# A change to a kernel

A Trainium2 kernel in raw Bass. Each change is traced through the code before it is run; then its result is given, and at the end why.

## The inputs

The reference program's inputs, by name, type and shape:

~~~text
x: float32 [32, 128, 2048]
cond_128: float32 [32, 128]
fside_S_0: float32 [128]
L0_cond_W0: float32 [128, 128]
L0_cond_b0: float32 [128]
L0_cond_W1: float32 [128, 128]
L0_cond_b1: float32 [128]
L0_cond_W2: float32 [128, 8]
L0_cond_b2: float32 [8]
L0_cond_weight: float32 [8, 128, 128, 1]
L0_cond_bias_k: float32 [8, 128]
L0_ffn_W: float32 [2048, 2048]
L0_ffn_bias: float32 [2048]
L0_ffn_A: float32 [16, 16, 2048]
L0_ffn_Bf: float32 [16, 2048, 16]
L0_ffn_coeffs: float32 [16]
L0_ffn_scales: float32 [16]
L1_cond_weight: float32 [128, 32, 9]
L1_cond_c_weight: float32 [128, 128]
L1_ffn_up: float32 [16, 128, 512]
L1_ffn_down: float32 [16, 512, 128]
L1_ffn_perm: int32 [2048]
~~~

## The kernel

This version passes the check below. Parts that the changes do not touch are left out, as marked.

~~~python
import concourse.bass as bass
from concourse import mybir
from contextlib import ExitStack
F32 = mybir.dt.float32
F32R = mybir.dt.float32r
I32 = mybir.dt.int32
ALU = mybir.AluOpType
ACT = mybir.ActivationFunctionType
AX = mybir.AxisListType
P = 128
NB, C, L = 32, 128, 2048
DC = L // P
HALF = L // 2
# ... lines 14 to 16 left out
G, GC, TAPS, S = 4, 32, 9, 4
Q = L // S
H, M = 16, 512
# ... lines 20 to 22 left out
SB = RB // C
LEAD = 20
def wait(eng, sem, value):
    if isinstance(value, int) and value <= 0:
        return
    eng.wait_ge(sem, value)
def fp32(ap):
    return ap.bitcast(F32)
QUADS = 32
FINAL = QUADS // 2
EARLY = 16
# ... lines 34 to 47 stand in the diff
    def __init__(self, nc, ctx):
# ... lines 49 to 52 left out
        self.kern = sb("kern", [P, L])
        self.u_s = sb("u_s", [P, L + 4])
        self.x1_s = sb("x1_s", [P, 2, HALF])
        self.cbias = sb("cbias", [P, G, NB])
        self.w_hi = [sb(f"w_hi{k}", [P, 4, 512], F32R) for k in range(7)]
        self.w_lo = [sb(f"w_lo{k}", [P, 4, 512], F32R) for k in range(7)]
        self.res_out = [sem(f"res_out{m}") for m in range(4)]
        self.cw_in, self.pad_ready = sem("cw_in"), sem("pad_ready")
        self.w_in = [sem(f"w_in{j}") for j in range(4)]
        self.wsplit_hi, self.wsplit_lo = sem("wsplit_hi"), sem("wsplit_lo")
# ... lines 63 to 76 left out
def moves(place, before=TILES):
    return sum(2 - resident(t) for t in range(before) if room(t) == place)
def sweep(q):
    return q // 8
def batch(q, j):
    return 4 * (q % 8) + j
def mix_slot(n):
    return ITEMS * (n // 8) + MIX_SLOT[n % 8]
def mixed_at(q, t):
    return [n for n in range(8 * FINAL, 8 * QUADS) if mix_slot(n) == ITEMS * q + t]
def biased_at(q, t, delay):
    return [n for n in range(8 * FINAL) if ITEMS * (n // 8) + BIAS_SLOT[n % 8] + delay == ITEMS * q + t]
def place_of(n):
    q, i = divmod(n, 8)
    if q < FINAL:
        return batch(q, i // 2), HALVES[sweep(q)][0], i % 2
    blk, p = PIECES[i]
    return batch(q, 2 * p + blk // 2), HALVES[sweep(q)][0], blk % 2
def layer0_block(nc, sh, x, x_t, cond_w, bias_k, cond_t, w0, b0, w1, b1, w2, b2, w_t, bias, lora_a, lora_b, coeffs, scales,
                 conv_w, ctx_w, fside, ident, up, down, aggw_d, weff_d, t_d, xb_d, x1_d):
    with ExitStack() as ctx:
# ... lines 98 to 101 left out
        kern = sh.kern
        tw_hi, tw_lo = sh.w_hi, sh.w_lo
# ... lines 104 to 129 left out
        ps_v = ctx.enter_context(nc.psum_tensor("ps_v", [P, 2, HALF], F32))
# ... lines 131 to 138 left out
        ps_w = [ps_v[:, n // 2, n % 2 * 512:(n % 2 + 1) * 512] for n in range(4)]
# ... lines 140 to 142 left out
        bias_s = rs_s = x_n2[:, 0, :]
        res = [sh.u_s[:, 1028:1540], sh.u_s[:, 1540:2052], x_n2[:, 1, 0:512], x_n2[:, 1, 512:1024]]
# ... lines 145 to 149 left out
                     raw[2 * p + 1][:, 0:512], raw[2 * p + 1][:, 512:1024], raw[2 * p][:, 512:1024]] for p in range(2)]
# ... lines 151 to 157 stand in the diff
        wt_moved = [sem(f"wt_moved{j}") for j in range(10)]
# ... lines 159 to 163 left out
        t_ready, twhi_ready, twlo_ready = sem("t_ready"), sem("twhi_ready"), sem("twlo_ready")
        raw_in = [sem(f"raw_in{j}") for j in range(4)]
        agg_in, agghi_ready, agglo_ready = sem("agg_in"), sem("agghi_ready"), sem("agglo_ready")
        bias_in, sums_ready, rs_mm, rs_ready = sem("bias_in"), sem("sums_ready"), sem("rs_mm"), sem("rs_ready")
        res_in, res_set, e_ready, mixed = [sem(f"res_in{m}") for m in range(4)], sem("res_set"), sem("e_ready"), sem("mixed")
        vhi_ready, vlo_ready, mix_mm = sem("vhi_ready"), sem("vlo_ready"), sem("mix_mm")
        s_ready, hi_ready, lo_ready, item_mm = sem("s_ready"), sem("hi_ready"), sem("lo_ready"), sem("item_mm")
# ... lines 171 to 174 left out
        mix_in, mix_out = sem("mix_in"), sem("mix_out")
        ctx_in, cw_zero, ctx_mm, ctx_read = sem("ctx_in"), sem("cw_zero"), sem("ctx_mm"), sem("ctx_read")
# ... lines 177 to 179 left out
        def room_free(eng, place, before=TILES):
# ... lines 181 to 187 left out
        def freed_chunks(q, t):
            n = 2 * (ITEMS * (q - QUADS + 1) + t - 6)
            return range(n, n + 2) if 0 <= n < EARLY else ()
        def piece(d, n):
            b, half, sub = place_of(n)
            return d[b, :, 2 * half + sub, :]
        def half_sum(q, p, blk):
            n = 8 * q + PIECES.index((blk, p))
            b, half = batch(q, 2 * p + blk // 2), HALVES[sweep(q)][0]
# ... lines 197 to 202 left out
        def mixes(q):
            return ((q % 8 - 1, 0), (q % 8 - 1, 1)) if 1 <= q % 8 <= 4 and q < 24 else ()
        def mix_count(q):
            return 8 * sweep(q) + 2 * (q % 8 - 1)
        def product_from(q, t, n):
            g = ITEMS * q + t + n
            return divmod(g, ITEMS) if 0 <= g < LAST else None
# ... lines 210 to 216 left out
        def sum_piece(eng, engine, q, c):
            n = mix_count(q) + c
            half = HALVES[sweep(q) + 1][0]
            total = sums[half].rearrange("p (b n) -> p b n", b=2)[:, :, c * 256:(c + 1) * 256]
            top, low = mix[:, 0:2, :], mix[:, 2:4, :]
            if q == 1:
                engine.tensor_tensor(total, top, low, ALU.add).then_inc(sums_ready, 1)
            else:
                eng.wait_ge(sums_ready, sums_count(n - 1))
                engine.tensor_tensor(total, total, top, ALU.add).then_inc(sums_ready, 1)
                eng.wait_ge(sums_ready, sums_count(n) - 1)
                engine.tensor_tensor(total, total, low, ALU.add).then_inc(sums_ready, 1)
        @block.sync
        def _(sp):
# ... lines 231 to 265 left out
            def load_r(q, p, blk):
                v_room_free(sp, q, p, blk)
                sp.dma_start(r_s[p][blk], half_sum(q, p, blk)).then_inc(r_in[p][blk], 16)
            def load_mix(q, i, c):
                oh, dh = HALVES[sweep(q) + 1]
                n = mix_count(q) + c
                if n == 0:
                    for place in range(10):
                        sp.wait_ge(wt_moved[place], 16 * moves(place))
                    for j in range(2):
                        sp.wait_ge(aggw_out[j], 16 * 4)
                wait(sp, mix_out, 16 * n)
                for e in range(2):
# ... lines 279 to 284 stand in the diff
                    load_a(0)
# ... lines 286 to 298 left out
            def slot(q, t):
                if q == 8 and t == 3:
# ... lines 301 to 322 stand in the diff
                            sp.wait_ge(sh.res_out[m], 16 * 2 * 25)
# ... lines 324 to 331 stand in the diff
                c, j = t // 2, t // 2 % 2
                half = t % 2
                pe.wait_ge(alo_ready, c + 1)
                wait(pe, tile_sum, t - 1)
                for kc in range(KC):
                    if t < 2:
                        pe.wait_ge(blo_ready, 2 * half + kc + 1)
                    for w, b in ((a_hi, b_hi), (a_hi, b_lo), (a_lo, b_hi)):
                        for n in range(2):
                            at = half * HALF + n * 512
# ... lines 342 to 346 left out
            def mix_experts(half):
                for c in range(4):
                    wait(pe, aggw_ready, 4 * (half - 1) + c + 1)
                    here = slice(32 * c, 32 * (c + 1))
                    nc.tensor.matmul(ps_w[c], bd[here].rearrange("p b g -> p (b g)"),
                                     experts[here, half * 512:(half + 1) * 512], start=True, stop=True).then_inc(aggw_mm, 1)
# ... lines 353 to 373 left out
            def mix_v(n):
                i = n - 8 * FINAL
                blk, p = PIECES[n % 8]
                j = 2 * p + blk // 2
                pe.wait_ge(vlo_ready, i + 1)
                wait(pe, mixed, i - 3)
                if n % 8 == 0:
# ... lines 381 to 387 stand in the diff
                                          stop=(a is agg_lo))
                mm.then_inc(mix_mm, 1)
# ... lines 390 to 396 stand in the diff
                mm.then_inc(rs_mm, 1)
            for t in range(TILES):
# ... lines 399 to 402 left out
                elif t == 1:
# ... lines 404 to 409 left out
                elif t == 4:
# ... lines 411 to 414 left out
                elif t == 6:
                    pe.wait_ge(sm_step, 8)
                    nc.tensor.matmul(ps_b, bk_s[:], bd[0:K, :, 0], start=True, stop=True).then_inc(mlp_mm, 1)
# ... lines 418 to 433 stand in the diff
                                                  ctx_w_s[:, g * GC:(g + 1) * GC], ctx_c_s, start=True, stop=True)
                    mm.then_inc(ctx_mm, 1)
                for n in mixed_at(q, t):
# ... lines 437 to 443 left out
        def v_ready(eng, n):
            q = n // 8
            blk, p = PIECES[n % 8]
# ... lines 447 to 451 left out
        def _(act):
# ... lines 453 to 480 left out
            def split(q, t):
                g, k, p = ITEMS * q + t, t // 2, t % 2
                source_ready(act, q, k, p)
                wait(act, item_mm, g - RING + 1)
                if 0 < g < RING:
                    act.wait_ge(tile_mm, TILES)
                nc.scalar.activation(ring_hi[g % RING][:].rearrange("p a n -> p (a n)"), ring_raw[p][k],
                                     ACT.Copy).then_inc(hi_ready, 1)
# ... lines 489 to 512 left out
            def store_mixed(n):
                act.wait_ge(aggw_mm, n + 1)
                wait(act, aggw_out[n % 2], 16 * (n // 2))
                nc.scalar.activation(aggw_stage[n % 2], ps_w[n % 4], ACT.Copy).then_inc(aggw_ready, 1)
                act.wait_ge(aggw_ready, n + 1)
                at = n % 4 * HALF + n // 4 * 512
                act.dma_start(aggw_d[:, at:at + 512], aggw_stage[n % 2]).then_inc(aggw_out[n % 2], 16)
            def store_r(q, p, blk):
                v_ready(act, 8 * q + PIECES.index((blk, p)))
                act.dma_start(half_sum(q, p, blk), r_s[p][blk]).then_inc(r_out[p][blk], 16)
            def split_agg(q):
                act.wait_ge(agg_in, 64 * (q - FINAL + 1))
                wait(act, mix_mm, 8 * (q - FINAL))
                nc.scalar.activation(agg_hi[:], agg[:], ACT.Copy).then_inc(agghi_ready, 1)
            def split_v(n):
                i = n - 8 * FINAL
                blk, p = PIECES[n % 8]
                v_ready(act, n)
                wait(act, mix_mm, i - 1)
                nc.scalar.activation(v_hi[n % 2][:], r_s[p][blk], ACT.Copy).then_inc(vhi_ready, 1)
# ... lines 533 to 536 left out
            def take_rows(half):
                act.wait_ge(rs_mm, half + 1)
                if half == 0:
                    act.wait_ge(res_set, 8 * FINAL)
                else:
                    act.wait_ge(e_ready, 64)
                nc.scalar.activation(rs_s, ps_v[:, 0, :], ACT.Copy).then_inc(rs_ready, 1)
            def add_bias_of_mix(n):
                b, half, sub = place_of(n)
                act.wait_ge(rs_ready, half + 1)
                act.wait_ge(res_set, n - 1)
                if n == 8 * FINAL:
                    act.wait_ge(mlp_act, 4)
                if n == 8 * 24:
                    act.wait_ge(mix_out, 16 * 24)
                nc.scalar.activation(e_room(n), rs_s[:, sub * 512:(sub + 1) * 512], ACT.Identity,
                                     scale=aggb_s[:, b:b + 1]).then_inc(e_ready, 1)
            def store_res(n):
                if n < 8 * FINAL:
                    act.wait_ge(res_set, n + 1)
                else:
                    act.wait_ge(mixed, n - 8 * FINAL + 1)
                act.dma_start(piece(xb_d if n < 8 * FINAL else x1_d, n), res[n % 4]).then_inc(sh.res_out[n % 4], 16)
            def load_tw(n, k):
# ... lines 561 to 568 left out
                act.dma_start(fp32(tw_lo[k][:]), src).then_inc(tw_in[k % 2], 16)
            def split_tw(n, k):
                act.wait_ge(tw_in[k % 2], 16 * ((3 if k % 2 else 4) * (n - 1) + k // 2 + 1))
                nc.scalar.activation(tw_hi[k][:], fp32(tw_lo[k][:]), ACT.Copy).then_inc(twhi_ready, 1)
            def split_early(n):
                act.wait_ge(sh.w_in[n % 4], 16 * (n // 4 + 1))
                act.wait_ge(item_mm, ITEMS * (QUADS - 1) + 2 * (n // 4) + 2)
                nc.scalar.activation(tw_hi[n // 4][:, n % 4, :], w_stage[n % 5], ACT.Copy).then_inc(sh.wsplit_hi, 1)
            def store_mix(q, i, c):
# ... lines 578 to 616 stand in the diff
            for dst, src in ((b0_s, b0.rearrange("(p a) -> p a", a=1)), (w1_s, w1), (b1_s, b1.rearrange("(p a) -> p a", a=1)),
                             (w2_s, w2), (b2_s, b2.rearrange("(a k) -> a k", a=1).to_broadcast([NB, K])), (bk_s, bias_k)):
                pool.dma_start(dst[:], src).then_inc(mlp_in, 16)
            pool.dma_start(id_s[:], ident[0:NB, 0:NB]).then_inc(const_in, 16)
# ... lines 621 to 623 left out
            def make_t(i):
# ... lines 625 to 627 left out
                if i == 0:
                    nc.gpsimd.tensor_tensor(sums[0], b1, b2, ALU.add).then_inc(sums_ready, 1)
# ... lines 630 to 645 left out
            def sum1(q, p):
# ... lines 647 to 651 left out
                nc.gpsimd.tensor_tensor(s1[:, p, :], a21, a22, ALU.add).then_inc(s_ready, 1)
            def sum3(q, p):
# ... lines 654 to 656 left out
                nc.gpsimd.tensor_tensor(a21, a11, a21, ALU.subtract).then_inc(s_ready, 1)
            def sum2(q, p):
                a11 = raw[2 * p][:, 0:512]
                pool.wait_ge(s_ready, 8 * q + 2 + p + 1)
                pool.wait_ge(lo_ready, ITEMS * q + p + 1)
                nc.gpsimd.tensor_tensor(a11, s1[:, p, :], a11, ALU.subtract).then_inc(s_ready, 1)
            def sum4(q, p):
                a12, s2 = raw[2 * p][:, 512:1024], raw[2 * p][:, 0:512]
# ... lines 665 to 675 stand in the diff
                pool.wait_ge(e_ready, n - 8 * FINAL + 1)
                nc.gpsimd.tensor_tensor(res[n % 4], res[n % 4], e, ALU.add).then_inc(res_set, 1)
# ... lines 678 to 685 stand in the diff
                pool.wait_ge(t_ready, 16 + 4 * n + 1)
                nc.gpsimd.tensor_tensor(b12, b22, b12, ALU.subtract).then_inc(t_ready, 1)
                pool.wait_ge(t_ready, 16 + 4 * n + 2)
                nc.gpsimd.tensor_tensor(b22, b22, b11, ALU.subtract).then_inc(t_ready, 1)
                pool.wait_ge(t_ready, 16 + 4 * n + 3)
                nc.gpsimd.tensor_tensor(b21, b21, b22, ALU.subtract).then_inc(t_ready, 1)
# ... lines 692 to 697 stand in the diff
                    for r in range(S):
                        pool.dma_start(fs_s[r * GC:(r + 1) * GC, :], fside).then_inc(ctx_in, 16)
                    pool.wait_ge(cw_zero, 1)
                    nc.gpsimd.memset(sh.u_s[:, 0:1], 0.0).then_inc(sh.pad_ready, 1)
                    nc.gpsimd.memset(sh.u_s[:, Q + 1:Q + 3], 0.0).then_inc(sh.pad_ready, 1)
                    nc.gpsimd.memset(sh.u_s[:, 2 * Q + 3:2 * Q + 4], 0.0).then_inc(sh.pad_ready, 1)
                    return
                s = part - 1
                for tau in (-1, 0, 1):
# ... lines 707 to 709 left out
                    dst = kern[s * GC:(s + 1) * GC, 0:CW].rearrange("p (g m) -> p g m", g=G)
# ... lines 711 to 723 stand in the diff
                        sum2(q, 1)
                    if t in (1, 2):
                        sum4(q, t - 1)
                if q + 1 < QUADS:
                    if t in (10, 11):
                        sum1(q + 1, t - 10)
                    if t in (12, 13):
# ... lines 731 to 747 stand in the diff
            dve.wait_ge(scale_in, 2 * 16)
# ... lines 749 to 755 left out
            def split_b(n):
                c, cols = pieces[n]
                dve.wait_ge(bhi_ready, n + 1)
                nc.vector.tensor_tensor(b_lo[:, c, cols], b_s[c][:, cols], fp32(b_hi[:, c, cols]),
                                        ALU.subtract).then_inc(blo_ready, 1)
# ... lines 761 to 765 left out
            def add(t):
# ... lines 767 to 796 left out
            def split(q, t):
                g, k, p = ITEMS * q + t, t // 2, t % 2
                dve.wait_ge(hi_ready, g + 1)
                wait(dve, item_mm, g - RING + 1)
                nc.vector.tensor_tensor(ring_lo[g % RING][:].rearrange("p a n -> p (a n)"), ring_raw[p][k],
                                        fp32(ring_hi[g % RING][:].rearrange("p a n -> p (a n)")),
                                        ALU.subtract).then_inc(lo_ready, 1)
# ... lines 804 to 831 left out
            def take(q, t):
                k, p = t // 2, t % 2
                blk = (R11, R11, R12, R22, R22, R21, R12)[k]
# ... lines 835 to 851 left out
            def split_agg(q):
                dve.wait_ge(agghi_ready, q - FINAL + 1)
                wait(dve, mix_mm, 8 * (q - FINAL))
                nc.vector.tensor_tensor(agg_lo[:], agg[:], fp32(agg_hi[:]), ALU.subtract).then_inc(agglo_ready, 1)
            def split_v(n):
                i = n - 8 * FINAL
                blk, p = PIECES[n % 8]
                dve.wait_ge(vhi_ready, i + 1)
                wait(dve, mix_mm, i - 1)
                nc.vector.tensor_tensor(v_lo[n % 2][:], r_s[p][blk], fp32(v_hi[n % 2][:]), ALU.subtract).then_inc(vlo_ready, 1)
            def take_mixed(n):
                i = n - 8 * FINAL
                dve.wait_ge(mix_mm, i + 1)
                dve.wait_ge(res_set, n + 1)
                nc.vector.tensor_tensor(res[n % 4], ps_w[n % 4], res[n % 4], ALU.add).then_inc(mixed, 1)
            def split_tw(n, k, part):
# ... lines 868 to 898 stand in the diff
                        for part in range(2):
                            split_tw(n, at // 2, 2 * (at % 2) + part)
                if q == 26 and t == 6:
                    dve.wait_ge(ctx_mm, 1)
                    nc.vector.tensor_tensor(sh.cbias[:], ps_ctx.rearrange("p (g b) -> p g b", g=G),
                                            fs_s.unsqueeze(2).to_broadcast([P, G, NB]), ALU.add).then_inc(ctx_read, 1)
            quads(slot, -3)
def layer1_block(nc, sh, x1_d, up, down, perm, ident, z_d, y_d, out):
    with ExitStack() as ctx:
# ... lines 908 to 913 left out
        w_hi = sh.w_hi + [sb("w_hi7", [P, 4, 512], F32R)]
        w_lo = sh.w_lo + [sb("w_lo7", [P, 4, 512], F32R)]
# ... lines 916 to 934 left out
        small_in, w_in = sem("small_in"), sh.w_in
        wsplit_hi, wsplit_lo = sh.wsplit_hi, sh.wsplit_lo
# ... lines 937 to 956 left out
        stage = [sh.kern[:, j * M:(j + 1) * M] for j in range(4)]
# ... lines 958 to 962 left out
        CHUNKS = 2 * H
        def chunk(w, n):
            return w[n // 4][:, n % 4, :]
# ... lines 966 to 991 left out
        def lead(k):
            return isinstance(k, int) and k < 0
        def chunks_of(k, h):
            n = EARLY + 2 * (H * k + h + LEAD - 4)
            return range(n, n + 2) if EARLY <= n < CHUNKS else ()
# ... lines 997 to 1019 left out
        def ahead(k, h):
# ... lines 1021 to 1032 left out
        def before(k, h, n=1):
# ... lines 1034 to 1037 left out
        def _(sp):
            sp.dma_start(id_s[:], ident).then_inc(small_in, 16)
            sp.dma_start(idx[:], perm).then_inc(small_in, 16)
            def load_x1(k, h):
                u, _, b, g = conv_unit(k, h)
# ... lines 1043 to 1048 stand in the diff
                    scattered = 16 * (H // 2) * k
                    if not isinstance(k, int):
# ... lines 1051 to 1054 left out
                if isinstance(k, int) and v == 0:
# ... lines 1056 to 1075 left out
            def store_z(k, h, parity):
                u = conv_unit(k, h)[0] - 2
                jb = (h + LEAD - 2) // G % SB
                ahead = (h + LEAD - 2) // G // SB
                if jb == 0:
                    wait(sp, tlo_ready, H * (k + ahead - 1))
                    sp.sem_inc(block_gathered, 1)
                sp.wait_ge(zt_ready, u + 1)
                for w in range(4):
                    sp.dma_start(z_d[(parity + ahead) % 2][w * 512:(w + 1) * 512, jb * C:(jb + 1) * C]
                                 .rearrange("(q r) n -> q r n", r=S), zt_of(*before(k, h, 2))[:, w, :, :]).then_inc(z_out[jb % 2], 16)
            def step(k, h, parity):
                u = H * k + h + LEAD
                if lead(k) and u < H - 2:
# ... lines 1090 to 1095 stand in the diff
                    load_x1(*after(*after(k, h)))
                if isinstance(k, int) and k == BLOCKS - 1 and h in (3, 5, 7, 9):
                    load_last_x1((h - 3) // 2)
                if final_exists(k, h, 0):
# ... lines 1100 to 1115 stand in the diff
# ... lines 1116 to 1120 left out
                pool.sem_inc(gather_clear, 1)
# ... lines 1122 to 1137 stand in the diff
                        pool.wait_ge(xlo_ready, H - 1)
# ... lines 1139 to 1142 left out
                if isinstance(k, int) and H * k + h == STEPS - H - 1:
                    gather(k + 1, 2, 1 - parity)
                if ahead(k, h) and exists(k, h, 3):
# ... lines 1146 to 1240 left out
        def _(act):
            def split_kernel(g):
                here = slice(3 * g * P, 3 * (g + 1) * P)
                nc.scalar.activation(cw_hi[:].rearrange("p a b -> p (a b)")[:, here], cw_stage[:, here],
# ... lines 1245 to 1250 stand in the diff
                act.wait_ge(xp_in[xp_of(k, h)], 64 * xp_loads(k, h))
                if isinstance(k, int) and u == 2:
                    act.wait_ge(sh.pad_ready, 7)
                wait(act, conv_done, u - 1 if paired(k, h) else u)
                nc.scalar.activation(xp_pair[pair_of(k, h)][0], xp[xp_of(k, h)], ACT.Copy).then_inc(xhi_ready, 1)
            def split_t(k, h):
# ... lines 1257 to 1259 left out
                if isinstance(k, int) and s == STEPS - LEAD + 1:
# ... lines 1261 to 1314 left out
        def _(dve):
            def split_kernel(g):
                here = slice(3 * g * P, 3 * (g + 1) * P)
                dve.wait_ge(wsplit_hi, EARLY + g + 1)
# ... lines 1319 to 1328 stand in the diff
                wait(dve, conv_done, u - 1 if paired(k, h) else u)
                hi, lo = xp_pair[pair_of(k, h)]
                nc.vector.tensor_tensor(lo, xp[xp_of(k, h)], fp32(hi), ALU.subtract).then_inc(xlo_ready, 1)
            def split_t(k, h):
# ... lines 1333 to 1335 left out
                if isinstance(k, int) and s == STEPS - LEAD + 1:
                    dve.wait_ge(conv_done, STEPS)
                hi, lo = t_pair(k, h)
                nc.vector.tensor_tensor(lo, t_s[j], fp32(hi), ALU.subtract).then_inc(tlo_ready, 1)
# ... lines 1340 to 1363 left out
            def split_g(k, h, mc):
# ... lines 1365 to 1375 left out
                nc.vector.tensor_tensor(g_lo[:, mc, :], g_s[:, mc, :], fp32(g_hi[:, mc, :]),
                                        ALU.subtract).then_inc(glo_ready, 1)
            def step(k, h, parity):
                if not lead(k) and exists(k, h, 1) and not early(*after(k, h)):
# ... lines 1380 to 1387 stand in the diff
                    take_final(*before(k, h))
                if not lead(k) and exists(k, h, LEAD + 1):
                    split_x(*after(k, h))
                if isinstance(k, int) and H * k + h == -1:
# ... lines 1392 to 1423 left out
        sh = Shared(nc, ctx)
# ... lines 1425 to 1472 left out
~~~

## The check

Each version is built for the chip and then run in the instruction-level simulator with its race detector on. The run must end, and the outputs must be finite and agree with the reference within bounds. A version can fail by a data race, a semaphore race, a deadlock, NaN or inf, wrong values, a read of memory that it has not written, or a refusal by the build. The simulator fills memory that was never written with NaN and refuses most reads of bytes that still belong to an earlier tile.

## Change 1, to the kernel above

~~~diff
--- before.py
+++ after.py
@@ -34,14 +34,14 @@
 ITEMS = 14
 RING = 4
 LAST = QUADS * ITEMS
-TRAIL = 8
+TRAIL = 9
 HALVES = ((0, 0), (1, 1), (0, 1), (1, 0))
 TILES = 32
 R11, R12, R21, R22 = range(4)
 T_B11, T_B21, T_T2, T_T1, T_T3, T_T4, T_B22 = range(7)
 PIECES = ((R11, 0), (R11, 1), (R22, 0), (R22, 1), (R21, 0), (R21, 1), (R12, 0), (R12, 1))
-MIX_SLOT = (6, 7, 12, 13, 14, 15, 16, 17)
-BIAS_SLOT = (5, 6, 8, 9, 10, 11, 13, 14)
+MIX_SLOT = (6, 8, 11, 12, 14, 15, 16, 18)
+BIAS_SLOT = (1, 2, 4, 6, 8, 9, 11, 13)
 def weight_chunk(up, down, n):
     return (up, down)[n % 2][:, n // 2, :]
 class Shared:
@@ -151,7 +151,7 @@
         w_stage = [s1[:, 0, :], s1[:, 1, :], agg[:].rearrange("p j o -> p (j o)"), raw[1][:, 0:512], raw[3][:, 0:512]]
         CW = G * 3 * P
         ctx_w_s, ctx_c_s, fs_s = kern[:, CW:CW + C], kern[:, CW + C:CW + C + NB], kern[:, CW + C + NB:CW + C + NB + G]
-        ps_ctx = ps_w[3][:, 0:G * NB]
+        ps_ctx = ps_w[2][:, 0:G * NB]
         scale_in, cond_in, mlp_in, const_in = (sem(n) for n in ("scale_in", "cond_in", "mlp_in", "const_in"))
         b_in = [sem(f"b_in{n}") for n in range(2 * KC)]
         a_in = [sem(f"a_in{j}") for j in range(2)]
@@ -279,6 +279,13 @@
                     dc = 8 * dh + i + 4 * e
                     sp.dma_start(mix[:, 2 * e:2 * e + 2, :], weff_d[oh, dc * P:(dc + 1) * P, :]
                                  .rearrange("p (b n) -> p b n", b=2)[:, :, c * 256:(c + 1) * 256]).then_inc(mix_in, 16)
+            def load_early(n):
+                if n == 2:
+                    sp.wait_ge(agglo_ready, QUADS - FINAL)
+                elif n < 5:
+                    sp.wait_ge(lo_ready, ITEMS * (QUADS - 1) + (7, 8, None, 9, 10)[n])
+                wait(sp, sh.wsplit_lo, n - 3)
+                sp.dma_start(w_stage[n % 5], weight_chunk(up, down, n)).then_inc(sh.w_in[n % 4], 16)
             for n, (c, cols) in enumerate(pieces):
                 sp.dma_start(b_s[c][:, cols], lora_b[c * P:(c + 1) * P, cols]).then_inc(b_in[n], 16)
                 if n == 0:
@@ -301,22 +308,25 @@
                     sp.wait_ge(res_set, 8 * q)
                     load_bias(1)
                 if FINAL <= q < QUADS:
-                    for start, blk in ((0, R22), (2, R12), (4, R21)):
-                        if t in (start, start + 1):
-                            load_r(q, t - start, blk)
-                if FINAL <= q + 1 < QUADS and t in (7, 8):
-                    load_r(q + 1, t - 7, R11)
+                    for blk, at in ((R22, (0, 1)), (R12, (2, 4)), (R21, (5, 6))):
+                        if t in at:
+                            load_r(q, at.index(t), blk)
+                if FINAL <= q + 1 < QUADS and t in (7, 9):
+                    load_r(q + 1, t // 9, R11)
                 if q + 1 < QUADS and 8 <= t < 12:
                     load_raw(q + 1, (1, 3, 0, 2)[t - 8])
                 if FINAL <= q + 1 < QUADS and t == 10:
                     load_agg(q + 1)
-                if mixes(q) and t in (0, 5):
-                    load_mix(q, *mixes(q)[t // 5])
+                if mixes(q) and t in (0, 7):
+                    load_mix(q, *mixes(q)[t // 7])
                 for n in biased_at(q, t, 0):
                     load_res(n)
                 for n in range(8 * FINAL, 8 * QUADS):
-                    if mix_slot(n - 4) + 4 == ITEMS * q + t:
+                    if mix_slot(n - 4) + 5 == ITEMS * q + t:
                         load_res(n)
+                for n in range(EARLY if q == QUADS - 1 else 0):
+                    if t == ((5, 5, 5, 6, 7)[n] if n < 5 else 7 + (n - 4) // 2):
+                        load_early(n)
                 if q == 25 and t in (10, 11):
                     if t == 10:
                         for m in range(4):
@@ -324,8 +334,6 @@
                         sp.wait_ge(sh.pad_ready, 3)
                     sh.load_group(sp, x1_d, sh.xp[t - 10], t - 10, 0, t - 10)
             quads(slot)
-            for m in range(4):
-                sp.wait_ge(sh.res_out[m], 16 * 2 * QUADS)
         @block.tensor
         def _(pe):
             def lora(t):
@@ -381,7 +389,7 @@
                     pe.wait_ge(agglo_ready, n // 8 - FINAL + 1)
                 if n % 64 == 0:
                     pe.wait_ge(rs_ready, n // 64 - 1)
-                if n == 8 * 26 + 3:
+                if n == 8 * 26 + 2:
                     pe.wait_ge(ctx_read, 1)
                 for a, v in ((agg_hi, v_hi), (agg_hi, v_lo), (agg_lo, v_hi)):
                     mm = nc.tensor.matmul(ps_w[n % 4], a[:, j, :], v[n % 2][:], start=(a is agg_hi and v is v_hi),
@@ -390,7 +398,7 @@
             def sum_rows(half):
                 pe.wait_ge(sums_ready, sums_count(23 if half else 15))
                 pe.wait_ge(aggw_ready, 8)
-                wait(pe, mixed, 64 * half)
+                wait(pe, mixed, 62 * half)
                 for n in range(2):
                     mm = nc.tensor.matmul(ps_w[n], ones[:].to_broadcast([P, P]), sums[half][:, n * 512:(n + 1) * 512],
                                           start=True, stop=True)
@@ -418,16 +426,16 @@
             def slot(q, t):
                 if q < QUADS:
                     product(q, t)
-                if q == 0 and t in (2, 7):
+                if q == 0 and t in (2, 5):
                     if t == 2:
                         pe.wait_ge(experts_in, 16)
                         pe.wait_ge(mlp_act, 4)
-                    mix_experts(t // 7)
+                    mix_experts(t // 5)
                 if q in (FINAL, FINAL + 8) and t == 5:
                     sum_rows(q // 8 - 2)
                 if q == 26 and t == 5:
                     pe.wait_ge(ctx_in, 16 * 6)
-                    pe.wait_ge(mixed, 8 * (q - FINAL))
+                    pe.wait_ge(mixed, 8 * (q - FINAL) - 1)
                     for g in range(G):
                         for r in range(S):
                             mm = nc.tensor.matmul(ps_ctx[r * GC:(r + 1) * GC, g * NB:(g + 1) * NB],
@@ -578,39 +586,40 @@
                 act.wait_ge(t_ready, 16 + 4 * (mix_count(q) + c + 1))
                 act.dma_start(t_d[sweep(q), i, :, :, c * 256:(c + 1) * 256], mix[:]).then_inc(mix_out, 16)
             def slot(q, t):
-                for at, blk in ((4, R11), (10, R22), (12, R21)):
-                    if 0 <= q < FINAL and t in (at, at + 1):
-                        store_r(q, t - at, blk)
-                if 0 <= q - 1 < FINAL and t in (0, 1):
-                    store_r(q - 1, t, R12)
-                if q == 0 and 3 <= t < 12 and t != 7:
-                    store_mixed(t - 3 if t < 7 else t - 4)
-                if mixes(q) and t in (4, 9):
-                    store_mix(q, *mixes(q)[t // 9])
-                if FINAL <= q < QUADS and t == 4:
-                    split_agg(q)
-                for n in range(8 * FINAL, 8 * QUADS):
-                    if mix_slot(n) + 3 == ITEMS * q + t:
-                        store_res(n)
-                for n in biased_at(q, t, 3):
-                    store_res(n)
+                ahead = product_from(q, t, 3)
+                if ahead and ahead != (0, 0):
+                    split(*ahead)
                 for n in mixed_at(*divmod(ITEMS * q + t + 1, ITEMS)):
                     split_v(n)
+                if q in (FINAL, FINAL + 8) and t == 6:
+                    take_rows(q // 8 - 2)
+                for n in mixed_at(q, t):
+                    add_bias_of_mix(n)
+                if FINAL <= q < QUADS and t == 5:
+                    split_agg(q)
+                for n in freed_chunks(q, t):
+                    split_early(n)
                 for n in range(1, 4):
                     at = ITEMS * (q - 8 * n + 1) + t
                     if 0 <= at - 3 < 14 and (at - 3) % 2 == 0:
                         load_tw(n, (at - 3) // 2)
                     if 0 <= at - 6 < 14 and (at - 6) % 2 == 0:
                         split_tw(n, (at - 6) // 2)
-                ahead = product_from(q, t, 3)
-                if ahead and ahead != (0, 0):
-                    split(*ahead)
-                if q in (FINAL, FINAL + 8) and t == 6:
-                    take_rows(q // 8 - 2)
-                for n in mixed_at(q, t):
-                    add_bias_of_mix(n)
-                for n in freed_chunks(q, t):
-                    split_early(n)
+                for at, blk in ((4, R11), (10, R22), (12, R21)):
+                    if 0 <= q < FINAL and t in (at, at + 1):
+                        store_r(q, t - at, blk)
+                if 0 <= q - 1 < FINAL and t in (0, 1):
+                    store_r(q - 1, t, R12)
+                for n in range(8 * FINAL, 8 * QUADS):
+                    if mix_slot(n) + 3 == ITEMS * q + t:
+                        store_res(n)
+                for n in biased_at(q, t, 4):
+                    store_res(n)
+                if q == 0 and t in (3, 4, 6, 7):
+                    for n in range(2):
+                        store_mixed(2 * (3, 4, 6, 7).index(t) + n)
+                if mixes(q) and t in (6, 12):
+                    store_mix(q, *mixes(q)[t // 12])
             quads(slot, -3)
         @block.gpsimd
         def _(pool):
@@ -665,11 +674,6 @@
                 pool.wait_ge(s_ready, 8 * q + 4 + p + 1)
                 pool.wait_ge(lo_ready, ITEMS * q + 2 + p + 1)
                 nc.gpsimd.tensor_tensor(a12, a12, s2, ALU.subtract).then_inc(s_ready, 1)
-            def add_bias(n):
-                sub = place_of(n)[2]
-                pool.wait_ge(res_in[n % 4], 16 * (n // 4 + 1))
-                pool.wait_ge(bias_in, 16 * (sweep(n // 8) + 1))
-                nc.gpsimd.tensor_tensor(res[n % 4], res[n % 4], bias_s[:, sub * 512:(sub + 1) * 512], ALU.add).then_inc(res_set, 1)
             def add_e(n):
                 e = sums[0][:, n % 2 * 512:(n % 2 + 1) * 512] if n < 8 * 24 else aggw_stage[n % 2]
                 pool.wait_ge(res_in[n % 4], 16 * (n // 4 + 1))
@@ -678,8 +682,9 @@
             def mix_piece(q, c):
                 n = mix_count(q) + c
                 pool.wait_ge(mix_in, 32 * (n + 1))
-                if q >= FINAL:
-                    sum_piece(pool, nc.gpsimd, q, c)
+                if n == 0:
+                    pool.wait_ge(twlo_ready, 28)
+                sum_piece(pool, nc.gpsimd, q, c)
                 pool.wait_ge(sums_ready, sums_count(n))
                 b11, b12, b21, b22 = (mix[:, m, :] for m in range(4))
                 nc.gpsimd.tensor_tensor(b11, b12, b11, ALU.subtract).then_inc(t_ready, 1)
@@ -692,6 +697,7 @@
             def prepare_layer1(part):
                 if part == 0:
                     pool.wait_ge(rs_mm, 2)
+                    pool.wait_ge(res_set, 8 * 24)
                     nc.gpsimd.memset(kern[:, 0:CW], 0.0).then_inc(cw_zero, 1)
                     pool.dma_start(ctx_w_s, ctx_w).then_inc(ctx_in, 16)
                     pool.dma_start(ctx_c_s, cond_t).then_inc(ctx_in, 16)
@@ -711,13 +717,10 @@
                     off = (tau + 1) * P + lo * GC
                     pool.dma_start(dst[:, :, off:off + n * GC],
                                    conv_w[:, :, kr * GC:(kr + n) * GC]).then_inc(sh.cw_in, 16)
-            def load_early(n):
-                if n == 2:
-                    pool.wait_ge(agglo_ready, QUADS - FINAL)
-                elif n < 5:
-                    pool.wait_ge(lo_ready, ITEMS * (QUADS - 1) + (7, 8, None, 9, 10)[n])
-                wait(pool, sh.wsplit_lo, n - 3)
-                pool.dma_start(w_stage[n % 5], weight_chunk(up, down, n)).then_inc(sh.w_in[n % 4], 16)
+            def split_early(n):
+                pool.wait_ge(sh.wsplit_hi, n + 1)
+                nc.gpsimd.tensor_tensor(tw_lo[n // 4][:, n % 4, :], w_stage[n % 5], fp32(tw_hi[n // 4][:, n % 4, :]),
+                                        ALU.subtract).then_inc(sh.wsplit_lo, 1)
             def slot(q, t):
                 if 0 <= q < QUADS:
                     if t == 0:
@@ -731,17 +734,14 @@
                         sum3(q + 1, t - 12)
                     if t == 13:
                         sum2(q + 1, 0)
-                if mixes(q) and t in (2, 7):
-                    mix_piece(q, t // 7)
-                for n in biased_at(q, t, 2):
-                    add_bias(n)
+                if mixes(q) and t in (2, 9):
+                    mix_piece(q, t // 9)
                 for n in mixed_at(*divmod(ITEMS * q + t - 1, ITEMS)):
                     add_e(n)
                 if 24 <= q < 29 and t == 7:
                     prepare_layer1(q - 24)
-                for n in range(EARLY if q == QUADS - 1 else 0):
-                    if t == ((5, 5, 5, 6, 7)[n] if n < 5 else 7 + (n - 4) // 2):
-                        load_early(n)
+                for n in freed_chunks(q, t):
+                    split_early(n)
             quads(slot, -4)
         @block.vector
         def _(dve):
@@ -868,31 +868,27 @@
                 dve.wait_ge(twhi_ready, 28 + 7 * (n - 1) + k + 1)
                 nc.vector.tensor_tensor(tw_lo[k][:, part, :], fp32(tw_lo[k][:, part, :]), fp32(tw_hi[k][:, part, :]),
                                         ALU.subtract).then_inc(twlo_ready, 1)
-            def split_early(n):
-                dve.wait_ge(sh.wsplit_hi, n + 1)
-                nc.vector.tensor_tensor(tw_lo[n // 4][:, n % 4, :], w_stage[n % 5], fp32(tw_hi[n // 4][:, n % 4, :]),
-                                        ALU.subtract).then_inc(sh.wsplit_lo, 1)
+            def add_bias(n):
+                sub = place_of(n)[2]
+                dve.wait_ge(res_in[n % 4], 16 * (n // 4 + 1))
+                dve.wait_ge(bias_in, 16 * (sweep(n // 8) + 1))
+                nc.vector.tensor_tensor(res[n % 4], res[n % 4], bias_s[:, sub * 512:(sub + 1) * 512], ALU.add).then_inc(res_set, 1)
             def slot(q, t):
                 done = product_from(q, t, -1)
                 if done:
                     take(*done)
-                if FINAL <= q < QUADS and t == 4:
-                    split_agg(q)
-                for n in mixed_at(*divmod(ITEMS * q + t + 1, ITEMS)):
-                    split_v(n)
                 ahead = product_from(q, t, 3)
                 if ahead and ahead != (0, 0):
                     split(*ahead)
-                if q < FINAL and mixes(q) and t in (2, 7):
-                    dve.wait_ge(mix_in, 32 * (mix_count(q) + t // 7 + 1))
-                    if q == 1 and t == 2:
-                        dve.wait_ge(twlo_ready, 28)
-                    sum_piece(dve, nc.vector, q, t // 7)
+                for n in mixed_at(*divmod(ITEMS * q + t + 1, ITEMS)):
+                    split_v(n)
+                if FINAL <= q < QUADS and t == 5:
+                    split_agg(q)
+                for n in biased_at(q, t, 3):
+                    add_bias(n)
                 for n in range(8 * FINAL, 8 * QUADS):
                     if mix_slot(n) + 2 == ITEMS * q + t:
                         take_mixed(n)
-                for n in freed_chunks(q, t):
-                    split_early(n)
                 for n in range(1, 4):
                     at = ITEMS * (q - 8 * n + 1) + t - 7
                     if 0 <= at < 14:
@@ -1043,6 +1039,9 @@
                 wait(sp, xlo_ready, u - 3 if isinstance(u, int) and u < H + 2 else u - 1)
                 j = xp_of(k, h)
                 sh.load_group(sp, x1_d, xp[j], j, b, g)
+            def load_weights(n):
+                sp.wait_ge(wsplit_lo, G + max(n - 3, EARLY))
+                sp.dma_start(stage[n % 4], weight_chunk(up, down, n)).then_inc(w_in[n % 4], 16)
             def load_final(k, h, parity):
                 v, j, b, c = final_unit(k, h)
                 if h == 0:
@@ -1090,6 +1089,13 @@
                     load_x1(*after(*after(*after(*after(k, h)))))
                 elif lead(k) and u >= H:
                     load_x1(*after(*after(k, h)))
+                if lead(k):
+                    for n in chunks_of(k, h):
+                        if n + 4 < CHUNKS:
+                            load_weights(n + 4)
+                if isinstance(k, int) and H * k + h == 0:
+                    for m in range(4):
+                        sp.wait_ge(sh.res_out[m], 16 * 2 * QUADS)
                 if exists(k, h, LEAD - 2) and (h + LEAD - 2) % G == G - 1:
                     store_z(k, h, parity)
                 if not lead(k) and exists(k, h, LEAD + 2):
@@ -1100,16 +1106,23 @@
                     load_final(k, h, parity)
                 if final_exists(k, h, 2):
                     store_out(*before(k, h, 2))
-            sp.wait_ge(sh.pad_ready, 7)
+            sp.wait_ge(sh.pad_ready, 5)
+            load_x1(-2, 2 * H - LEAD + 3)
+            for m in range(2):
+                sp.wait_ge(sh.res_out[m], 16 * 2 * QUADS)
             load_x1(-2, 2 * H - LEAD + 2)
-            load_x1(-2, 2 * H - LEAD + 3)
+            for n in range(EARLY, EARLY + 4):
+                load_weights(n)
             drive(sp, step)
             finish()
             sp.wait_ge(o_out[0], 16 * ((STEPS - H) // 2))
             sp.wait_ge(o_out[1], 16 * ((STEPS - H) // 2))
         @block.gpsimd
         def _(pool):
-            for j in (2, 3):
+            for j in (3, 2):
+                if j == 2:
+                    for m in range(2):
+                        pool.wait_ge(sh.res_out[m], 16 * 2 * QUADS)
                 nc.gpsimd.memset(xp[j][:, 0:1], 0.0).then_inc(sh.pad_ready, 1)
                 nc.gpsimd.memset(xp[j][:, Q + 1:Q + 2], 0.0).then_inc(sh.pad_ready, 1)
             def gather(k, h, parity):
@@ -1122,16 +1135,14 @@
                 nc.gpsimd.indirect_dma_start(
                     out=t_s[j], out_offset=None, in_=z_d[parity],
                     in_offset=bass.IndirectOffsetOnAxis(ap=idx[:, h:h + 1], axis=0)).then_inc(t_in[j], 16)
-            def load_weights(n):
-                pool.wait_ge(wsplit_lo, G + max(n - 3, EARLY))
-                pool.dma_start(stage[n % 4], weight_chunk(up, down, n)).then_inc(w_in[n % 4], 16)
-            for n in range(EARLY, EARLY + 4):
-                load_weights(n)
+            def split_weights(n):
+                pool.wait_ge(wsplit_hi, G + n + 1)
+                nc.gpsimd.tensor_tensor(chunk(w_lo, n), stage[n % 4], fp32(chunk(w_hi, n)),
+                                        ALU.subtract).then_inc(wsplit_lo, 1)
             def step(k, h, parity):
                 if lead(k):
                     for n in chunks_of(k, h):
-                        if n + 4 < CHUNKS:
-                            load_weights(n + 4)
+                        split_weights(n)
                 if exists(k, h, 2) and not ahead(k, h):
                     if isinstance(k, int) and H * k + h == -2:
                         pool.wait_ge(small_in, 32)
@@ -1245,6 +1256,9 @@
                                      ACT.Copy).then_inc(wsplit_hi, 1)
             def split_weights(n):
                 act.wait_ge(w_in[n % 4], 16 * (n // 4 + 1))
+                if n == CHUNKS - 4:
+                    for m in (2, 3):
+                        act.wait_ge(sh.res_out[m], 16 * 2 * QUADS)
                 nc.scalar.activation(chunk(w_hi, n), stage[n % 4], ACT.Copy).then_inc(wsplit_hi, 1)
             def split_x(k, h):
                 u, j, _, _ = conv_unit(k, h)
@@ -1319,10 +1333,6 @@
                 nc.vector.tensor_tensor(cw_lo[:].rearrange("p a b -> p (a b)")[:, here], cw_stage[:, here],
                                         fp32(cw_hi[:].rearrange("p a b -> p (a b)")[:, here]),
                                         ALU.subtract).then_inc(wsplit_lo, 1)
-            def split_weights(n):
-                dve.wait_ge(wsplit_hi, G + n + 1)
-                nc.vector.tensor_tensor(chunk(w_lo, n), stage[n % 4], fp32(chunk(w_hi, n)),
-                                        ALU.subtract).then_inc(wsplit_lo, 1)
             def split_x(k, h):
                 u, j, _, _ = conv_unit(k, h)
                 dve.wait_ge(xhi_ready, u + 1)
@@ -1380,8 +1390,6 @@
                     split_t(*after(k, h))
                 if lead(k):
                     split_x(*after(k, h))
-                    for n in chunks_of(k, h):
-                        split_weights(n)
                 if exists(k, h, LEAD - 1):
                     take_z(*before(k, h))
                 if final_exists(k, h, 1):
~~~

### Trace

1. Hunks in order.
- Constants: `TRAIL` 9, new `MIX_SLOT` and `BIAS_SLOT`.
- `ps_ctx` moves from `ps_w[3]` to `ps_w[2]`; the guards on `ctx_read` and `mixed` change with it.
- SP gains `load_early`; the slots of `load_r`, `load_mix` and `load_res` shift. SP's closing `res_out` waits are removed.
- `sum_rows` waits `62 * half`; `mix_experts(1)` goes to t=5.
- ACT's slot is reordered; `store_mixed` runs in pairs; `store_mix` is at t=6 and 12.
- Pool takes all `sum_piece` calls and `split_early`, and loses `add_bias` to DVE. `prepare_layer1` waits on `res_set`.
- Layer 1: `load_weights` moves from Pool to SP and `split_weights` from DVE to Pool. The `res_out` waits are spread over SP, Pool and ACT.

2. `wait(pe, mixed, 62 * half)`: can `sum_rows(1)` overwrite an unread bank? It writes `ps_w[0]` and `ps_w[1]`. The count 62 covers i=0..61; i=62 and 63 use `ps_w[2]` and `ps_w[3]`. Each `ps_w` is 512 fp32, one 2 KiB bank by the Trainium skill's PSUM page, so a late `take_mixed` reads a different bank. `take_rows` reads `ps_v[:, 0, :]`, the same first two banks, and `mix_v(192)` waits `rs_ready` 2. Closed.

3. `ps_ctx` in `ps_w[2]`: the last user is n=8*25+6, i=78, slot 16, so PE (26,2). `mixed >= 79` covers its `take_mixed`. The next user is n=8*26+2, guarded by `n == 8 * 26 + 2` waiting `ctx_read`. The bank agrees on both sides.

4. Mix schedule, per residue n%8.
- Mix slots: 6, 8, 11, 12, 14, 15, 16, 18.
- Loads at `mix_slot(n - 4) + 5`: 5, 6, 7, 9, 11, 13, 16, 17. Each comes before its `add_e` at mix+1: 7, 9, 12, 13, 15, 16, 17, 19.
- The store that a load needs is at `mix_slot(n-4)+3`, two slots earlier.
- `add_bias_of_mix(n)` waits `res_set` n-1, meaning `add_e(n-2)`: n=6 at 16 needs 15, n=7 at 18 needs 16, the next n=0 at 20 needs 17.
- `mix_v` waits i-3: n=4 at 14 needs the take at 8; n=7 at 18 needs 14; the next n=0 at 20 needs 16.
No wait points forward. The last store for q=31 is 18+3=21, trailing t=7, inside `TRAIL` 9.

5. `load_r` against the pieces. R12 of q-1 mixes at 16 and 18, so it splits at (q,1) and (q,3); loads at t=2 and 4 follow. DVE first takes R12 for items 4 and 5 at t=5 and 6. R21 splits at 13 and 14, loads at (q,5),(q,6), and is taken from item 10. R11 splits at 5 and 7, loads at 7 and 9; `t // 9` gives 0 and 1. R22 splits at 10 and 11 and reloads at the next t=0,1. `v_room_free` is left out, but the order needs no later SP work.

6. `split_agg` at t=5 waits `mix_mm` 8*(q-16). The last mix of q-1 is slot 18, PE (q,4), and `mix_v` of the new quad is at t=6. ACT and DVE both run split, `split_v`, `split_agg`, so neither waits on the other out of turn.

7. Bias on DVE. n=0 loads at (0,1), adds at 4, stores at 5; n=4 loads at 8. n=127 loads at (15,13), adds at (16,2), and `take_rows(0)` at (16,6) waits `res_set` 128. Does `res_set` now have two writers that mix? Pool's first `add_e(128)` needs `e_ready` 1, which needs `rs_ready`, which needs 128 DVE increments. So the counts are ordered. The first loads come four slots earlier than before; the body of `load_res` and its room guards are left out.

8. `sum_piece` on Pool. The removed DVE waits were `mix_in` and `twlo_ready` 28. Pool has `mix_in, 32 * (n + 1)` and waits `twlo_ready` at n==0. For q=1 neither piece reads `sums`; later ones wait `sums_count`. Loads at 0 and 7, pieces at 2 and 9, stores at 6 and 12; the t=7 load waits `mix_out` of the t=6 store. `twlo_ready` does not depend on Pool past (1,2) in the printed order.

9. `mix_experts(1)` at PE (0,5) waits `aggw_ready` 1..4. ACT copies n=0,1 at t=3 and n=2,3 at t=4. ACT's `split` there waits at most `item_mm` 4, and `store_r(0,0,R11)` at t=4 waits the take of item 2. All precede PE's t=5.

10. `load_early` on SP loses Pool's program order after `sum2`, which reads `s1`. Can the DMA into `s1[:, 0, :]` overtake that read? It waits `lo_ready` 434+7, past item 6. `sum2` makes the source in `raw[2 * p][:, 0:512]` and increments `s_ready`; if the omitted `source_ready` waits for it at an earlier item, the chain passes through `hi_ready` and `lo_ready`. The constants were already needed for the splits' reads. At n=5 SP waits `wsplit_lo` 2, and Pool splits n=0,1 at t=6 while their loads were issued at t=5: no cycle. n=14,15 at t=12 wait 11 and 12, reached by t=11.

11. `wsplit_lo` now has Pool and DVE increments. Can a kernel increment satisfy an early wait? DVE's `split_kernel(0)` waits `wsplit_hi` 17, after ACT's chunk 15, whose load followed SP's wait for 12. `load_weights(16..19)` waits 20, and Pool's next increment needs that load, so 20 means all 16+4. PE's waits are left out, but until those loads Pool cannot exceed 16, so a count of 17 implies a kernel part.

12. Pool subtracts into `tw_lo` and `w_lo`, F32R in SBUF. The Trainium skill bars Pool from PSUM; it does not say that Pool cannot write this dtype.

13. Removed `res_out` waits. `res[0]` and `res[1]` are `u_s` columns 1028..2051. Pool waits m=0,1 before `xp[2]`, and SP does before `load_x1` of u=2, having loaded u=3 first. `pad_ready` is 3+2=5 after j=3, then 7, as ACT waits at u==2. `res[2]` and `res[3]` are guarded at chunk 28, the first of `w_hi7`; the address map is left out. For DRAM, lead loads reach u=21, batch 5, written in quad 25. Only the last stores, batches 28..31, lack a direct wait until step 0, where SP waits for all four.

14. Layer 1 SP: `load_weights(n + 4)` waits `G+n+1`, from Pool's `split_weights(n)` in the same lead step; Pool's gathers begin at step -2 while chunks end at -9. `store_z` comes afterwards, and earlier stores are already issued. No cycle is visible.

15. Weighing: no printed line gives a fault. The riskiest new access is layer 1 reuse of layer 0 space while the last stores fly; the `res_out` waits before `xp[2]`, at chunk 28 and at step 0 close what is visible. The remaining doubt is the hidden allocation and the earlier `load_res`. The forecast is a pass.

Verdict before the run: it passes the check (chance of passing: 72 in 100).

### Result

The version passed the check. It also gave the right result on a Trainium2 chip.

## Why change 1 passed

A near version failed with a data race:

~~~text
RaceCondition: Single-core race (core 0)
WRITE(kern) without proper synchronization with prior op READ(kern) which is Pool instruction #446, but this WRITE is only synchronized with Pool instructions through #445. The current op is SDMA packets on SWDGE queue 0 (qPoolDynamic) engines 0,1,2,3,4,5,6,7,8,9,10,11,12,13,14,15 (#11 on engine 0).
Prior Instruction I-13338 :  PL TensorTensor wait:S[e_ready]>=64 out=[dt.float32@x_n2_set+1536:[[2048, 128], [1, 512]]] in=[dt.float32@x_n2_set+1536:[[2048, 128], [1, 512]], dt.float32@kern_set+1536:[[2048, 128], [1, 512]]] op=AluOpType.add  update:S[res_set]++1
[cut]
~~~

From that version to this one (the hunks that bear on the fault; 15 others are left out):

~~~diff
--- before.py
+++ after.py
@@ -690,4 +698,5 @@
                 if part == 0:
                     pool.wait_ge(rs_mm, 2)
+                    pool.wait_ge(res_set, 8 * 24)
                     nc.gpsimd.memset(kern[:, 0:CW], 0.0).then_inc(cw_zero, 1)
                     pool.dma_start(ctx_w_s, ctx_w).then_inc(ctx_in, 16)
~~~

The fragile place is `prepare_layer1(0)`. At n=191 `add_e` reads `sums[0]` columns 512 to 1023, which the message locates at `kern` 1536. The DMA into `ctx_w_s` writes `kern[:, CW:CW+C]`, with CW = 4·3·128 = 1536.

In the near version the only wait in `prepare_layer1(0)` before that DMA was `rs_mm` 2; `pool.wait_ge(cw_zero, 1)` comes after it. The message names Pool's `e_ready` >= 64 instruction, and 191 − 128 + 1 = 64. The writer is a Pool-queue DMA ordered only through #445, while the read is #446.

The kernel before the change was covered indirectly. `wait(pe, mixed, 64 * half)` let `rs_mm` reach 2 only after `take_mixed(191)`, which waits `res_set` 192. The new `62 * half` reaches only `take_mixed(189)`, so `res_set` 190.

`pool.wait_ge(res_set, 8 * 24)` restores the count of 192, which `add_e(191)` itself supplies. That add is issued at (24,5), before (24,7), so the wait cannot deadlock.

The rule comes from the message and the code: issuing the DMA from Pool after the add does not order it behind the add's read; a completion wait or an explicit drain must. The near version was the run that shows this; its effect on a chip is not run.

The trace in hindsight. The forecast was right, but the decisive access was missed. Step 2 weighed `62 * half` for PSUM banks alone and ended "Closed"; that count also dropped the order of `add_e(191)` before the `kern` DMA. Step 1 listed the new `res_set` wait, and no later step examined it.

Step 13 is not shown by the printed lines: "Only the last stores, batches 28..31, lack a direct wait until step 0". SP's printed waits before step 0 are 16·2·25 for all four and 16·2·32 for m=0,1, so for the m=2,3 stores from quad 25 up to the last ones it rests on the left-out body of `load_res`.

Steps 5, 7, 8, 9, 10, 11 and 13 leaned on left-out lines; step 10 guessed at `source_ready`. The simulator pass settles those doubts for the simulator only; the chip result was also right.

To carry over. When a semaphore count is lowered because the guarded banks allow it, list what else that count proved for later waiters, above all for a DMA that reuses a buffer an earlier compute instruction on the issuing engine still reads.
